# Release and completion signalling of PSUM banks 4 and 5 on the Vector engine in the attention phase, with the matching SP waits

A Trainium2 kernel in raw Bass, reviewed for correctness before it was run.

## The reference

~~~python
import numpy as np
import jax
import jax.numpy as jnp
def _softmax(x, axis=-1):
    return jax.nn.softmax(x, axis=axis)
def _gelu(x):
    return jax.nn.gelu(x, approximate=True)
def _silu(x):
    return jax.nn.silu(x)
def _sigmoid(x):
    return jax.nn.sigmoid(x)
def _layernorm(x, axis=-1, eps=1e-05):
    m = jnp.mean(x, axis=axis, keepdims=True)
    v = jnp.var(x, axis=axis, keepdims=True)
    return (x - m) / jnp.sqrt(v + eps)
def _scatter_add(tgt, idx, src, axis=0):
    return tgt.at[idx].add(src)
def _segment_sum(src, seg, n):
    return jax.ops.segment_sum(src, seg, n)
kernel_name = 'mk_flamingo_gated_d1_seqx_r2_73ea10'
def setup_inputs(seed: int=0):
    np.random.seed(seed)
    _w = jnp.asarray
    def _rec_inputs():
        import jax
        import jax.numpy as jnp
        _rk = jax.random.key(seed)
        x = 2.818e-05 + 1 * jax.random.normal(jax.random.fold_in(_rk, 1), (4, 1024, 512), jnp.float32)
        _lenS = 1024 - jax.random.randint(jax.random.fold_in(_rk, 7), (4,), 0, max(1, 1024 // 4) + 1, jnp.int32)
        _lenS2 = 1024 - jax.random.randint(jax.random.fold_in(_rk, 8), (4,), 0, max(1, 1024 // 4) + 1, jnp.int32)
        _ctx_2048P = jax.random.normal(jax.random.fold_in(_rk, 11), (4, 16, 1024), jnp.float32)
        _ctx_2048c = jax.random.dirichlet(jax.random.fold_in(_rk, 511), 0.3 * jnp.ones((16,), jnp.float32), (4, 1024))
        _ctx_2048t = jnp.einsum('bsk,bkd->bsd', _ctx_2048c, _ctx_2048P)
        _ctx_2048t = _ctx_2048t * jax.lax.rsqrt(jnp.mean(jnp.square(_ctx_2048t)) + 1e-12) * 0.953939
        ctx_2048 = -0.000125008 + 0.999885 * (_ctx_2048t + 0.3 * jax.random.normal(jax.random.fold_in(_rk, 611), (4, 1024, 1024), jnp.float32))
        _validS = jnp.arange(1024)[None, :] < _lenS[:, None]
        _validS2 = jnp.arange(1024)[None, :] < _lenS2[:, None]
        _causal = jnp.tril(jnp.ones((1024, 1024), dtype=bool))
        mask_BxS2_fk1 = jnp.where(jnp.broadcast_to(_validS2[:, :], (4, 1024)), 1.0, 0.0).astype(jnp.float32)
        _g = jax.random.normal(jax.random.fold_in(_rk, 9001), (2, 1), jnp.float32)
        _g = jnp.sign(_g) * jnp.maximum(jnp.abs(_g), 1.0) + (_g == 0) * 1.0
        g_xattn = _g[0]
        g_ffn = _g[1]
        return (x, ctx_2048, mask_BxS2_fk1, g_xattn, g_ffn)
    x, ctx_2048, mask_BxS2_fk1, g_xattn, g_ffn = _rec_inputs()
    def _L0_xattn_setup():
        import jax, jax.numpy as jnp
        import numpy as np
        B, S, T = (32, 256, 256)
        SRC_SIZE, TGT_SIZE, OUT_SIZE, NUM_HEAD = (1024, 512, 512, 8)
        HEAD_DIM = OUT_SIZE // NUM_HEAD
        key = jax.random.key(seed)
        ks = jax.random.split(key, 12)
        src = jax.random.normal(ks[0], (B, S, SRC_SIZE), dtype=jnp.float32)
        tgt = jax.random.normal(ks[1], (B, T, TGT_SIZE), dtype=jnp.float32)
        src_mask = (jax.random.uniform(ks[2], (B, S)) > 0.3).astype(jnp.float32)
        src_mask = src_mask.at[:, 0].set(1.0)
        tgt_mask = (jax.random.uniform(ks[3], (B, T)) > 0.3).astype(jnp.float32)
        tgt_mask = tgt_mask.at[:, 0].set(1.0)
        def lin(k, out_f, in_f):
            return jax.random.normal(k, (out_f, in_f), dtype=jnp.float32) / np.sqrt(in_f)
        W_src = lin(ks[4], 2 * OUT_SIZE, SRC_SIZE)
        b_src = jnp.zeros((2 * OUT_SIZE,), jnp.float32)
        W_tgt = lin(ks[5], OUT_SIZE, TGT_SIZE)
        b_tgt = jnp.zeros((OUT_SIZE,), jnp.float32)
        W_out = lin(ks[6], OUT_SIZE, OUT_SIZE + TGT_SIZE)
        b_out = jnp.zeros((OUT_SIZE,), jnp.float32)
        return {'src': src, 'tgt': tgt, 'src_mask': src_mask, 'tgt_mask': tgt_mask, 'W_src': W_src, 'b_src': b_src, 'W_tgt': W_tgt, 'b_tgt': b_tgt, 'W_out': W_out, 'b_out': b_out}
    _L0_xattn_all = _L0_xattn_setup()
    _L0_xattn_in = {k: v for k, v in _L0_xattn_all.items() if k in ('W_src', 'b_src', 'W_tgt', 'b_tgt', 'W_out', 'b_out')}
    del _L0_xattn_all
    def _L0_ffn_setup():
        import jax, jax.numpy as jnp
        import numpy as np
        B, S, D_MODEL, D_HIDDEN = (4, 1024, 512, 2048)
        def act_quant(x):
            scale = 127.0 / jnp.clip(jnp.max(jnp.abs(x), axis=-1, keepdims=True), 1e-05)
            return jnp.clip(jnp.round(x * scale), -128, 127) / scale
        def weight_quant(w):
            scale = 1.0 / jnp.clip(jnp.mean(jnp.abs(w)), 1e-05)
            return jnp.clip(jnp.round(w * scale), -1, 1) / scale
        def bit_linear(x, w):
            xq = x + jax.lax.stop_gradient(act_quant(x) - x)
            wq = w + jax.lax.stop_gradient(weight_quant(w) - w)
            return jnp.einsum('bsd,hd->bsh', xq, wq)
        def depthwise_conv1d(x_bcl, w, b):
            y = jax.lax.conv_general_dilated(x_bcl, w, window_strides=(1,), padding=[(1, 1)], dimension_numbers=('NCH', 'OIH', 'NCH'), feature_group_count=x_bcl.shape[1])
            return y + b[None, :, None]
        key = jax.random.key(seed)
        ks = jax.random.split(key, 5)
        lim1 = 1.0 / np.sqrt(D_MODEL)
        lim2 = 1.0 / np.sqrt(D_HIDDEN)
        limc = 1.0 / np.sqrt(3.0)
        return {'x': jax.random.normal(ks[0], (B, S, D_MODEL), dtype=jnp.float32), 'w1': jax.random.uniform(ks[1], (D_HIDDEN, D_MODEL), jnp.float32, -lim1, lim1), 'conv_w': jax.random.uniform(ks[2], (D_HIDDEN, 1, 3), jnp.float32, -limc, limc), 'conv_b': jax.random.uniform(ks[3], (D_HIDDEN,), jnp.float32, -limc, limc), 'w2': jax.random.uniform(ks[4], (D_MODEL, D_HIDDEN), jnp.float32, -lim2, lim2)}
    _L0_ffn_all = _L0_ffn_setup()
    _L0_ffn_in = {k: v for k, v in _L0_ffn_all.items() if k in ('w1', 'conv_w', 'conv_b', 'w2')}
    del _L0_ffn_all
    return {'x': x, 'ctx_2048': ctx_2048, 'mask_BxS2_fk1': mask_BxS2_fk1, 'g_xattn': g_xattn, 'g_ffn': g_ffn, 'L0_xattn_W_src': _L0_xattn_in['W_src'], 'L0_xattn_b_src': _L0_xattn_in['b_src'], 'L0_xattn_W_tgt': _L0_xattn_in['W_tgt'], 'L0_xattn_b_tgt': _L0_xattn_in['b_tgt'], 'L0_xattn_W_out': _L0_xattn_in['W_out'], 'L0_xattn_b_out': _L0_xattn_in['b_out'], 'L0_ffn_w1': _L0_ffn_in['w1'], 'L0_ffn_conv_w': _L0_ffn_in['conv_w'], 'L0_ffn_conv_b': _L0_ffn_in['conv_b'], 'L0_ffn_w2': _L0_ffn_in['w2']}
def reference(x, ctx_2048, mask_BxS2_fk1, g_xattn, g_ffn, L0_xattn_W_src, L0_xattn_b_src, L0_xattn_W_tgt, L0_xattn_b_tgt, L0_xattn_W_out, L0_xattn_b_out, L0_ffn_w1, L0_ffn_conv_w, L0_ffn_conv_b, L0_ffn_w2):
    import jax
    import jax.numpy as jnp
    def _L0_xattn_ref(src, tgt, src_mask, tgt_mask, W_src, b_src, W_tgt, b_tgt, W_out, b_out):
        import jax, jax.numpy as jnp
        import numpy as np
        B, S, T = (32, 256, 256)
        SRC_SIZE, TGT_SIZE, OUT_SIZE, NUM_HEAD = (1024, 512, 512, 8)
        HEAD_DIM = OUT_SIZE // NUM_HEAD
        b, s, _ = src.shape
        t = tgt.shape[1]
        src_trans = jnp.einsum('bsf,of->bso', src, W_src) + b_src
        tgt_trans = jnp.einsum('btf,of->bto', tgt, W_tgt) + b_tgt
        src_trans = src_trans * src_mask[:, :, None]
        tgt_trans = tgt_trans * tgt_mask[:, :, None]
        src_key, src_val = jnp.split(src_trans, 2, axis=2)
        k = src_key.reshape(b, s, NUM_HEAD, HEAD_DIM)
        v = src_val.reshape(b, s, NUM_HEAD, HEAD_DIM)
        q = tgt_trans.reshape(b, t, NUM_HEAD, HEAD_DIM)
        scores = jnp.einsum('bthd,bshd->bhts', q, k) / np.sqrt(HEAD_DIM)
        scores = jnp.where(src_mask[:, None, None, :] == 0, -jnp.inf, scores)
        attn = jax.nn.softmax(scores, axis=-1)
        tgt_update = jnp.einsum('bhts,bshd->bthd', attn, v).reshape(b, t, OUT_SIZE)
        cat_tgt = jnp.concatenate([tgt, tgt_update], axis=2)
        return jnp.einsum('btf,of->bto', cat_tgt, W_out) + b_out
    def _L0_ffn_ref(x, w1, conv_w, conv_b, w2):
        import jax, jax.numpy as jnp
        import numpy as np
        B, S, D_MODEL, D_HIDDEN = (4, 1024, 512, 2048)
        def act_quant(x):
            scale = 127.0 / jnp.clip(jnp.max(jnp.abs(x), axis=-1, keepdims=True), 1e-05)
            return jnp.clip(jnp.round(x * scale), -128, 127) / scale
        def weight_quant(w):
            scale = 1.0 / jnp.clip(jnp.mean(jnp.abs(w)), 1e-05)
            return jnp.clip(jnp.round(w * scale), -1, 1) / scale
        def bit_linear(x, w):
            xq = x + jax.lax.stop_gradient(act_quant(x) - x)
            wq = w + jax.lax.stop_gradient(weight_quant(w) - w)
            return jnp.einsum('bsd,hd->bsh', xq, wq)
        def depthwise_conv1d(x_bcl, w, b):
            y = jax.lax.conv_general_dilated(x_bcl, w, window_strides=(1,), padding=[(1, 1)], dimension_numbers=('NCH', 'OIH', 'NCH'), feature_group_count=x_bcl.shape[1])
            return y + b[None, :, None]
        h = bit_linear(x, w1)
        h = depthwise_conv1d(h.transpose(0, 2, 1), conv_w, conv_b)
        h = h.transpose(0, 2, 1)
        h = jax.nn.silu(h)
        return bit_linear(h, w2)
    x = x + jnp.tanh(g_xattn[0]) * _L0_xattn_ref(ctx_2048, _layernorm(x, axis=-1), mask_BxS2_fk1, mask_BxS2_fk1, L0_xattn_W_src, L0_xattn_b_src, L0_xattn_W_tgt, L0_xattn_b_tgt, L0_xattn_W_out, L0_xattn_b_out)
    x = x + jnp.tanh(g_ffn[0]) * _L0_ffn_ref(_layernorm(x, axis=-1), L0_ffn_w1, L0_ffn_conv_w, L0_ffn_conv_b, L0_ffn_w2)
    return x
_drawn_inputs = setup_inputs
def setup_inputs(seed=0):
    import zlib
    import numpy as np
    out = dict(_drawn_inputs(seed))
    spreads = {'L0_xattn_b_src': (0.0, 0.1), 'L0_xattn_b_tgt': (0.0, 0.8), 'L0_xattn_b_out': (0.0, 0.1)}
    factors = {}
    for name, (base, spread) in spreads.items():
        noise = np.random.default_rng([zlib.crc32(name.encode()), seed]).standard_normal(out[name].shape)
        drawn = base * np.exp(spread * noise) if base else spread * noise
        out[name] = jnp.asarray(drawn.astype(out[name].dtype))
    for name, factor in factors.items():
        out[name] = (out[name] * factor).astype(out[name].dtype)
    return out
~~~

## The kernel before

This version failed with a data race:

~~~text
PsumBankConflict: PSUM bank conflict (core 0): PE WRITE(ps) and the earlier DVE READ(ps) both use PSUM bank 4, partitions 0-31, and nothing orders them: the earlier instruction is DVE instruction #568 and engine PE is only synchronized with DVE instructions through #567. Two engines may not access one 2048-byte PSUM bank within the same 32-partition quadrant at the same time, reads included and whether or not their bytes overlap (here partitions 0-15 on DVE and 0-127 on PE): the bank is one single-ported RAM per partition and the hardware does not arbitrate. On trn2 the NEFF runs to completion and NRT reports TRAINIUM_NC_ERROR_TYPE_PSUM_COLLISION (NRT_EXEC_COMPLETED_WITH_ERR, code 1004), a colliding read can return corrupted data and a colliding Activation or DVE write is mostly dropped; measured for every pairing of a PE write, an Activation read or write and a DVE read or write in one block, clean across quadrants and across banks. Order the two with a semaphore wait, or put them on different banks. (neuron-cc's scheduler fences such pairs, in a pass concourse does not run; Tile serializes the accesses to each PSUM bank.)
Prior Instruction I-5023 : DVE TensorTensor wait:S[dve_inv]>=1 out=[dt.float32r@mt_104_set+128:[[256, 16], [1, 128]]] in=[dt.float32@ps_set+2048:[[4096, 16], [1, 128]], dt.float32@mt_104_set:[[256, 16], [1, 128]]] op=AluOpType.subtract  update:S[dve_mt]++1
[cut]
~~~

Parts that the change does not touch are left out, as marked.

~~~python
from contextlib import ExitStack
import concourse.bass as bass
from concourse import mybir
F32 = mybir.dt.float32
F32R = mybir.dt.float32r
BF16 = mybir.dt.bfloat16
ALU = mybir.AluOpType
ACT = mybir.ActivationFunctionType
AX = mybir.AxisListType
P = 128
B, S, D, SRC = 4, 1024, 512, 1024
H, HD = 8, 64
HID = 2048
NT = S // P
KD, KS, KH = D // P, SRC // P, HID // P
CH = 512
NCH = B * S // CH
CT = CH // P
PAIRS = H // 2
MAGIC = 12582912.0
MASKED = -(2.0 ** 120)
LN_EPS = 1e-5
ds = bass.ds
NP = 6
def flamingo_gated_block(nc, x, ctxT, mask, mask_cols, g_x, g_f, wsT, bk_cols, b_v, wtT, bq_cols, woT, b_out,
                         w1T, conv_w, conv_b, w2T, ident_d, sum_d, ones_d, out):
    kd = nc.dram_tensor("k_split", (B * PAIRS, 2, P, S), F32).ap()
    qd = nc.dram_tensor("q_split", (B * PAIRS, 2, P, S), F32).ap()
    vd = nc.dram_tensor("v_full", (B * S, D), F32).ap()
    md = nc.dram_tensor("row_max", (B * PAIRS, 16, 2, P), F32).ap()
    base_d = nc.dram_tensor("base", (B * S, D), F32).ap()
    x2_d = nc.dram_tensor("x2", (B * S, D), F32).ap()
    w1q_d = nc.dram_tensor("w1_ternary", (D, HID), BF16).ap()
    w2q_d = nc.dram_tensor("w2_ternary", (HID, D), BF16).ap()
    with ExitStack() as ctx:
# ... lines 36 to 43 left out
        def sem(name):
            return ctx.enter_context(nc.semaphore(name))
        ps = ctx.enter_context(nc.psum_tensor("ps", [P, 8, 512], F32))
# ... lines 47 to 64 left out
        PERSIST = used["at"]
        wsh = sb("wsh", [P, KS, 2 * D], F32R)
        wsl = sb("wsl", [P, KS, 2 * D], F32R)
        WSTAGE = used["at"]
# ... lines 69 to 74 left out
        TOP_AB = used["at"]
# ... lines 76 to 87 left out
        TOP_A = used["at"]
        CRAW = (229344 - 4 * KS * CH) // 32 * 32
# ... lines 90 to 94 left out
        CHL = used["at"]
        chl = sb("chl", [P, 2, KS, CH], F32R)
        CHUNK_END = used["at"]
# ... lines 98 to 107 left out
        TOP_W = used["at"]
        SLOT = 4 * KS * CH
        VV = CHL + 4 * KD * CH
# ... lines 111 to 123 left out
        mcol = sb("mcol", [P, NCH * CT], F32)
        mt = sb("mt", [16, 2, P], F32R)
        zr = sb("zr", [P, 16], F32)
        assert used["at"] <= CHL + SLOT
        used["at"] = CHL + SLOT
        bx = sb("bx", [P, NT, D], F32)
        XN = used["at"]
# ... lines 131 to 140 left out
        D_SMALL = XN + 4 * NT * D + 8 * S
# ... lines 142 to 144 left out
        DIAG = used["at"]
# ... lines 146 to 199 left out
        pe_wsum = sem("pe_wsum")
        sp_craw = sem("sp_craw")
        sp_maskk = sem("sp_maskk")
        sp_wraw2 = sem("sp_wraw2")
        sp_k_out = [sem(f"sp_k_out{i}") for i in range(2)]
        sp_v_out = [sem(f"sp_v_out{i}") for i in range(2)]
        sp_wq_out = sem("sp_wq_out")
        sp_bconst = sem("sp_bconst")
        act_ch = sem("act_ch")
        dve_cl = sem("dve_cl")
        dve_b = sem("dve_b")
        act_b = sem("act_b")
        pe_bk = sem("pe_bk")
        pe_bv = sem("pe_bv")
        sp_qk = [sem(f"sp_qk{i}") for i in range(3)]
        sp_lo = [sem(f"sp_lo{i}") for i in range(2)]
        sp_vv = [sem(f"sp_vv{i}") for i in range(2)]
        sp_mrow = [sem(f"sp_mrow{i}") for i in range(2)]
        sp_mcol = sem("sp_mcol")
        sp_max_out = sem("sp_max_out")
        sp_maug = [sem(f"sp_maug{i}") for i in range(2)]
        sp_bx = sem("sp_bx")
        sp_x2_out = sem("sp_x2_out")
        sp_ffw = sem("sp_ffw")
        pool_zero = sem("pool_zero")
        pool_acc = sem("pool_acc")
        dve_mbias = sem("dve_mbias")
        dve_free4 = sem("dve_free4")
        dve_free5 = sem("dve_free5")
        dve_nm = sem("dve_nm")
        dve_mt = sem("dve_mt")
        dve_inv = sem("dve_inv")
        dve_un = sem("dve_un")
        dve_ul = sem("dve_ul")
        dve_x2 = sem("dve_x2")
        act_p = sem("act_p")
        act_uh = sem("act_uh")
        pe_mx = sem("pe_mx")
        pe_mt = sem("pe_mt")
        pe_st = sem("pe_st")
        pe_pv = sem("pe_pv")
        pe_z = sem("pe_z")
        pe_y = sem("pe_y")
        sp_xn_in = sem("sp_xn_in")
        sp_x2_in = sem("sp_x2_in")
        sp_out = sem("sp_out")
        sp_tick = sem("sp_tick")
        dve_tick = sem("dve_tick")
        dve_ln = sem("dve_ln")
        act_ln = sem("act_ln")
        dve_d = sem("dve_d")
        act_d = sem("act_d")
        pe_xt = sem("pe_xt")
        pe_row = sem("pe_row")
        pe_h = sem("pe_h")
        pool_tap = sem("pool_tap")
        pe_ct = sem("pe_ct")
        pe_ht = sem("pe_ht")
        pe_o = sem("pe_o")
        block = ctx.enter_context(nc.Block())
        AF_DVE = {name: i + 1 for i, name in enumerate([f"stat{j}" for j in range(CT)] + [f"aggr{j}" for j in range(CT)] + ["rstd"]
                                                       + [f"ln{j}" for j in range(CT)])}
        AF_DVE_N = len(AF_DVE)
        A_DVE = {}
        n = 0
# ... lines 265 to 269 left out
        A_DVE_N = n
        A_ACT = {name: i + 1 for i, name in enumerate([f"th{k}" for k in range(KD)] + [f"qh{m}" for m in range(PAIRS)])}
        A_ACT_N = len(A_ACT)
        B_DVE = {}
# ... lines 274 to 279 left out
        B_DVE_N = n
        B_ACT = {name: i + 1 for i, name in enumerate([f"kh{m}" for m in range(PAIRS)]
                                                      + [f"vh{j}" for j in range(CT)])}
        B_ACT_N = len(B_ACT)
        NG, UNITS, LEAD = B * PAIRS, 16 * B * PAIRS, 22
        LAST = 2 * NG - 1
        ZBLK = {4 * blk + 6: blk for blk in range(LAST)} | {4 * LAST + 5: LAST}
        TURNS = {8 * g - 3: g for g in range(1, NG)}
        YS = {32 * (b + 1) + i: [(b, i)] for b in range(B - 1) for i in range(NT)}
        for i, s in enumerate((128, 128, 129, 129, 132, 132, 133, 133)):
            YS.setdefault(s, []).append((B - 1, i))
        MACROS = 134
        use4, use5, inv = {}, {}, {}
        for n in range(LEAD):
            use4["a", n], use5["b", n] = len(use4), len(use5)
            if n == 15:
                use4["t", 0] = len(use4)
                inv["row", 0] = 1
        for s in range(MACROS):
            for n in (2 * s + LEAD, 2 * s + LEAD + 1):
                if n < UNITS:
                    use4["a", n], use5["b", n] = len(use4), len(use5)
            if s - 1 in ZBLK:
                inv["r", ZBLK[s - 1]] = len(inv) + 1
                inv["t", ZBLK[s - 1]] = len(inv) + 1
            if s in TURNS:
                use4["t", TURNS[s]] = len(use4)
                inv["row", TURNS[s]] = len(inv) + 1
            if s in ZBLK:
                use4["z", ZBLK[s]] = len(use4)
            for b, i in YS.get(s, ()):
                use5["y", b, i] = len(use5)
        def added(u):
            return 7 * (u // NT) + max(1, u % NT)
        def counts(names):
            return {name: i + 1 for i, name in enumerate(names)}, len(names)
        LN_DVE, LN_DVE_N = counts([f"stat{i}" for i in range(NT)] + [f"aggr{i}" for i in range(NT)] + ["rstd"]
# ... lines 317 to 319 left out
        LN_ACT, LN_ACT_N = counts(["std", "row"] + [f"xT{i}" for i in range(NT // 2)])
        D_DVE, D_DVE_N = counts(["g0", "g1"]
# ... lines 322 to 326 left out
        D_ACT, D_ACT_N = counts(["c1_0", "c2_0", "c1_1", "c2_1"]
# ... lines 328 to 345 left out
        N_SPLIT = len(splits)
        N_FAST = 4
        POOL_B, POOL_ALL = 2 * KS, 2 * (N_SPLIT - N_FAST)
# ... lines 349 to 352 left out
        def _(sp):
# ... lines 354 to 399 left out
                    if c:
                        sp.wait_ge(dve_a, (c - 1) * A_DVE_N + A_DVE[f"q{PAIRS - 1}"])
                    a_loads(b, half)
                    for _ in range(2):
                        if nxt[0] < N_SPLIT:
                            load_split(nxt[0])
                            nxt[0] += 1
                    a_stores(b, half)
                    if c + 2 < NCH:
                        load_x(c + 2, half)
                    sp.dma_start(base_d[ds(c * CH, CH), :].rearrange("(j p) d -> p j d", p=P), lna[:]).then_inc(sp_base_out, 16)
            def load_craw(b, half):
                sp.dma_start(craw[:], ctxT[ds(b, 1), :, half * CH:(half + 1) * CH].rearrange("a (k p) s -> p (a k) s", p=P)).then_inc(sp_craw, 16)
            def load_maskb(b, half):
                sp.dma_start(maskb[:], mask[ds(b, 1), half * CH:(half + 1) * CH].broadcast_to([P, CH])).then_inc(sp_maskk, 16)
            def load_wraw(c):
                for i, src in enumerate((w1_flat, w2_flat)):
                    sp.dma_start(wraw[:, i, :], src[ds(c * P, P), :]).then_inc(sp_wraw2, 16)
            def load_qk(g):
                sp.dma_start(qh[g % 3][:].bitcast(F32), qd[g, 0]).then_inc(sp_qk[g % 3], 16)
                sp.dma_start(kh[g % 3][:].bitcast(F32), kd[g, 0]).then_inc(sp_qk[g % 3], 16)
            def load_lo(g):
                sp.dma_start(ql[:, g % 2, :].bitcast(F32), qd[g, 1]).then_inc(sp_lo[g % 2], 16)
                sp.dma_start(kl[:, g % 2, :].bitcast(F32), kd[g, 1]).then_inc(sp_lo[g % 2], 16)
            def load_vv(g):
                b, m = g // PAIRS, g % PAIRS
                sp.dma_start(vv[:, g % 2], vd[b * S:(b + 1) * S, m * P:(m + 1) * P].rearrange("(j p) d -> p j d", p=P)).then_inc(sp_vv[g % 2], 16)
            def load_mrow(b):
                sp.dma_start(mbias[:, b % 2, :], mask[b:b + 1, :].broadcast_to([P, S])).then_inc(sp_mrow[b % 2], 16)
            def max_rows(g):
                sp.wait_ge(dve_mt, g + 1)
                sp.dma_start(md[g], mt[:].bitcast(F32)).then_inc(sp_max_out, 16)
                sp.wait_ge(sp_max_out, 16 * (g + 1))
                for e in range(2):
                    sp.dma_start(maug[64 * e:64 * e + 2, g % 2, :].bitcast(F32).rearrange("w (i t) -> w i t", t=P),
                                 md[g, 8 * e:8 * e + 8].rearrange("i w t -> w i t")).then_inc(sp_maug[g % 2], 16)
            def b_chunk(b, half, last):
                c = b * 2 + half
                if not last:
                    sp.wait_ge(dve_cl, c * KS + 2 * KS)
                    sp.sem_inc(sp_tick, 1)
                    load_craw(b + 1, half)
                for m in range(PAIRS):
                    sl = m % 2
                    sp.wait_ge(act_b, c * B_ACT_N + B_ACT[f"kh{m}"])
                    sp.sem_inc(sp_tick, 1)
                    sp.wait_ge(dve_b, c * B_DVE_N + B_DVE[f"kl{m}"])
                    sp.sem_inc(sp_tick, 1)
                    for w, t in ((0, kqh), (1, kql)):
                        sp.dma_start(kd[ds(b * PAIRS + m, 1), w, :, half * CH:(half + 1) * CH].rearrange("a p s -> (a p) s"),
                                     t[:, sl, :].bitcast(F32)).then_inc(sp_k_out[sl], 16)
                if not (last and half):
                    load_maskb(b + half, 1 - half)
                for j in range(CT):
                    sp.wait_ge(act_b, c * B_ACT_N + B_ACT[f"vh{j}"])
                    sp.sem_inc(sp_tick, 1)
                    sp.dma_start(vd[ds(c * CH + j * P, P), :], vst[:, j % 2, :]).then_inc(sp_v_out[j % 2], 16)
                sp.wait_ge(dve_b, c * B_DVE_N + B_DVE["wb1"])
                sp.sem_inc(sp_tick, 1)
                for i, dst in enumerate((w1q_flat, w2q_flat)):
                    sp.dma_start(dst[ds(c * P, P), :], wtb[:, i, :]).then_inc(sp_wq_out, 16)
# ... lines 461 to 470 left out
            for sl in range(2):
                sp.sem_inc(sp_v_out[sl], 16)
            sp.wait_ge(dve_cl, KS)
            load_craw(0, 1)
            with sp.Fori(0, B - 1) as b:
                for half in range(2):
                    b_chunk(b, half, False)
            b_chunk(B - 1, 0, True)
            for sl in range(2):
                sp.wait_ge(sp_q_out[sl], 32 + 64 * NCH)
                sp.wait_ge(sp_k_out[sl], 32 + 64 * (NCH - 1))
            sp.wait_ge(dve_cl, NCH * KS)
            load_qk(0)
            load_qk(1)
            b_chunk(B - 1, 1, True)
            for sl in range(2):
                sp.wait_ge(sp_k_out[sl], 32 + 64 * NCH)
                sp.wait_ge(sp_v_out[sl], 16 + 32 * NCH)
            sp.wait_ge(sp_wq_out, 16 + 32 * NCH)
            sp.wait_ge(pe_bv, NCH * CT + 8)
            sp.wait_ge(dve_b, NCH * B_DVE_N)
            load_mrow(0)
            sp.dma_start(mcol[:], mask_cols).then_inc(sp_mcol, 16)
            load_lo(0)
            load_vv(0)
            sp.dma_start(bx[:], base_d[0:S, :].rearrange("(j p) d -> p j d", p=P)).then_inc(sp_bx, 16)
            sp.dma_start(w1q[:], w1q_d.rearrange("(k p) o -> p k o", p=P)).then_inc(sp_ffw, 16)
            sp.dma_start(w2q[:], w2q_d.rearrange("(k p) o -> p k o", p=P)).then_inc(sp_ffw, 16)
            sp.wait_ge(pool_zero, 4)
            max_rows(0)
            def store_x2(b):
                sp.wait_ge(dve_x2, (b + 1) * NT)
                sp.dma_start(x2_d[b * S:(b + 1) * S, :].rearrange("(j p) d -> p j d", p=P), bx[:]).then_inc(sp_x2_out, 16)
            def load_xn(b):
                sp.dma_start(xn[:], x2_d[ds(b * S, S), :].rearrange("(j p) d -> p j d", p=P)).then_inc(sp_xn_in, 16)
            for g in range(NG):
                b = g // PAIRS
                if g:
                    sp.wait_ge(pe_st, 16 * g)
                if g + 2 < NG:
                    load_qk(g + 2)
                if g + 1 < NG:
                    load_lo(g + 1)
                    if g:
                        sp.wait_ge(pe_pv, 16 * g)
                    load_vv(g + 1)
                if g % PAIRS == 0 and b + 1 < B:
                    if b:
                        sp.wait_ge(dve_free5, use5["b", 64 * b - 1] + 1)
                        sp.wait_ge(dve_free4, use4["a", 64 * b - 1] + 1)
                    load_mrow(b + 1)
                if g % PAIRS == 1 and b:
                    store_x2(b - 1)
                    sp.wait_ge(sp_x2_out, 16 * b)
                    sp.dma_start(bx[:], base_d[b * S:(b + 1) * S, :].rearrange("(j p) d -> p j d", p=P)).then_inc(sp_bx, 16)
                if g + 1 < NG:
                    max_rows(g + 1)
            sp.wait_ge(pe_st, 16 * NG)
            load_xn(0)
            store_x2(B - 1)
            sp.wait_ge(sp_x2_out, 16 * B)
            def store_load(b):
                sp.wait_ge(sp_out, 16 * b + 16)
                sp.sem_inc(sp_tick, 1)
                sp.dma_start(x2[:], x2_d[ds(b * S, S), :].rearrange("(j p) d -> p j d", p=P)).then_inc(sp_x2_in, 16)
            def store(b):
                sp.wait_ge(dve_d, b * D_DVE_N + D_DVE_N)
                sp.sem_inc(sp_tick, 1)
                sp.dma_start(out[ds(b * S, S), :].rearrange("(j p) d -> p j d", p=P), x2[:]).then_inc(sp_out, 16)
            sp.sem_inc(sp_out, 16)
            with sp.Fori(0, B - 1) as b:
                store_load(b)
                sp.wait_ge(dve_ln, b * LN_DVE_N + LN_DVE_N)
                sp.sem_inc(sp_tick, 1)
                load_xn(b + 1)
                store(b)
# ... lines 547 to 550 left out
        def _(pool):
            for i in range(N_FAST, N_SPLIT):
# ... lines 553 to 555 left out
                pool.wait_ge(pool_split, 2 * (i - N_FAST) + 1)
                nc.gpsimd.tensor_tensor(lo, stage(i, hi), hi.bitcast(F32), ALU.subtract).then_inc(pool_split, 1)
            pool.wait_ge(dve_b, NCH * B_DVE_N)
            pool.wait_ge(pe_bv, NCH * CT + 8)
# ... lines 560 to 570 left out
            for blk in range(2 * NG):
                for j in range(1, NT):
# ... lines 573 to 577 left out
                    else:
                        pool.wait_ge(pool_acc, 7 * blk + j - 1)
                        first = acc[:, blk % 2, :]
                    nc.gpsimd.tensor_tensor(acc[:, blk % 2, :], first, pr[:, (8 * blk + j) % NP, :], ALU.add).then_inc(pool_acc, 1)
            with pool.Fori(0, B) as b:
                for j in range(KH):
                    pool.wait_ge(act_d, b * D_ACT_N + D_ACT[f"c2_{j}"])
                    nc.gpsimd.tensor_tensor(h[j % 3], h[j % 3], last_tap[j % 2][:], ALU.add).then_inc(pool_tap, 1)
        def c_act(act):
            def exp(u):
# ... lines 588 to 608 left out
        def _(act):
# ... lines 610 to 638 left out
            for sl in range(2):
                act.sem_inc(sp_q_out[sl], 32)
            a_chunk(0, True, False)
            with act.Fori(1, NCH - 1) as c:
# ... lines 643 to 665 left out
            for sl in range(2):
                act.sem_inc(sp_k_out[sl], 32)
            act.wait_ge(pe_ab, NCH * CT + CT)
            act.wait_ge(sp_base_out, 16 * NCH + 16)
# ... lines 670 to 749 left out
        def ln_steps(dve, b):
# ... lines 751 to 756 left out
            def aggregate():
                for i in range(NT):
                    done(f"stat{i}")
                    dve.sem_inc(dve_tick, 1)
                    dve.bn_aggr(mv2[:, i, :], st2[:, i, :]).then_inc(dve_ln, 1)
            def normal():
# ... lines 763 to 765 left out
                for i in range(NT):
                    dve.tensor_scalar(xn[:, i, :], xn[:, i, :], mv2[:, i, 0:1], rs2[:, 1, i:i + 1], ALU.subtract, ALU.mult).then_inc(dve_ln, 1)
            def maxes(i0):
                for i in range(i0, i0 + 4):
                    done(f"ln{i}")
                    dve.tensor_reduce(amax[:, i:i + 1], xn[:, i, :], AX.X, ALU.max, apply_absolute_value=True).then_inc(dve_ln, 1)
            def scales():
# ... lines 773 to 776 left out
                done("rec")
                dve.tensor_scalar(asc[:], asc[:], 127.0, None, ALU.mult).then_inc(dve_ln, 1)
                dve.tensor_scalar(adq[:], amax[:], deq1, None, ALU.mult).then_inc(dve_ln, 1)
                done("adq")
                dve.tensor_tensor(diag[:], ident[:].unsqueeze(1).broadcast_to([P, NT, P]),
                                  adq[:].unsqueeze(2).broadcast_to([P, NT, P]), ALU.mult).then_inc(dve_ln, 1)
            def integers(i0):
                for i in range(i0, i0 + 4):
                    dve.tensor_scalar(xn[:, i, :], xn[:, i, :], asc[:, i:i + 1], MAGIC, ALU.mult, ALU.add).then_inc(dve_ln, 1)
                    done(f"xr{i}")
                    dve.tensor_scalar(xi[:, i, :], xn[:, i, :], MAGIC, None, ALU.subtract).then_inc(dve_ln, 1)
            return [lambda: stats(0), lambda: stats(4), aggregate, normal, lambda: maxes(0),
                    lambda: (maxes(4), scales()), lambda: integers(0), lambda: integers(4)]
        def c_dve(dve):
            def tops(n):
                g, i, kk = n // 16, n % 16 // 2, n % 2
                b = g // PAIRS
                if n % 64 == 0 and b:
                    bias(b)
                for e, free, use in ((0, dve_free4, use4["a", n]), (1, dve_free5, use5["b", n])):
                    dve.wait_ge(pe_mx, n + 1)
                    c = (8 * e + i) * 2 + kk
                    dve.tensor_tensor_reduce(out=junk[:, e, :], in0=ps[:, 4 + e, :], in1=mbias[:, b % 2, kk * CH:(kk + 1) * CH], scale=-1.0,
                                             scalar=3.0e38, op0=ALU.add, op1=ALU.min, accum_out=nmv[:, c:c + 1]).then_inc(free, 1)
                if n % 16 == 15:
                    dve.wait_ge(dve_free4, use4["a", n] + 1)
                    dve.wait_ge(dve_free5, use5["b", n] + 1)
                    if g:
                        dve.wait_ge(pe_mt, g)
                    dve.tensor_reduce(nmt[:, 0:16], nmv[:].rearrange("p (c k) -> p c k", k=2), AX.X, ALU.min).then_inc(dve_nm, 1)
            def bias(b):
                dve.wait_ge(sp_mrow[b % 2], 16 * (b // 2 + 1))
                dve.tensor_scalar(mbias[:, b % 2, :], mbias[:, b % 2, :], 0.0, MASKED, ALU.is_equal, ALU.mult).then_inc(dve_mbias, 1)
                dve.wait_ge(dve_mbias, b + 1 + (b > 0))
            def rows(g):
                dve.wait_ge(pe_mt, g + 1)
                if g:
                    dve.wait_ge(sp_max_out, 16 * g)
                dve.tensor_copy(mt[:, 0, :], ps[0:16, 4, 0:P]).then_inc(dve_inv, 1)
                dve.wait_ge(dve_inv, inv["row", g])
                dve.tensor_tensor(mt[:, 1, :], ps[0:16, 4, 0:P], mt[:, 0, :].bitcast(F32), ALU.subtract).then_inc(dve_mt, 1)
                dve.sem_inc(dve_free4, 1)
            def sums(blk):
                dve.wait_ge(pe_z, blk + 1)
                dve.transpose(zt[:], ps[:, 4, :]).then_inc(dve_free4, 1)
            def inverse(blk):
                dve.wait_ge(dve_free4, use4["z", blk] + 1)
                dve.reciprocal(zr[:], zt[:].rearrange("p (a r) -> p a r", r=32)[:, :, 0]).then_inc(dve_inv, 1)
                dve.wait_ge(dve_inv, inv["r", blk])
                dve.transpose(rb[:].rearrange("p (a r) -> p a r", r=32), zr[:].unsqueeze(2).broadcast_to([P, 16, 32])).then_inc(dve_inv, 1)
            def normal(blk):
                dve.wait_ge(dve_inv, inv["t", blk])
                dve.wait_ge(pe_pv, 8 * blk + 8)
                if blk >= 2:
                    dve.wait_ge(dve_ul, blk - 1)
                dve.tensor_tensor(un[:, blk % 2, :], ps[:, 6 + blk % 2, :], rb[:], ALU.mult).then_inc(dve_un, 1)
            def lower(blk):
                m, t = blk % 8 // 2, blk % 2
                dve.wait_ge(act_uh, blk + 1)
                dve.tensor_tensor(ul[:, m, t * CH:(t + 1) * CH], un[:, blk % 2, :], uh[:, m, t * CH:(t + 1) * CH].bitcast(F32),
                                  ALU.subtract).then_inc(dve_ul, 1)
            def finish(b, i):
                if i == 0:
                    dve.wait_ge(sp_bx, 16 * (b + 1))
                dve.wait_ge(pe_y, b * NT + i + 1)
                dve.scalar_tensor_tensor(out=bx[:, i, :], in0=ps[:, 5, :], scalar=gate_x, in1=bx[:, i, :],
                                         op0=ALU.mult, op1=ALU.add).then_inc(dve_x2, 1)
                dve.sem_inc(dve_free5, 1)
            bias(0)
            dve.wait_ge(sp_mcol, 16)
            dve.tensor_scalar(mcol[:], mcol[:], 0.0, MASKED, ALU.is_equal, ALU.mult).then_inc(dve_mbias, 1)
            dve.wait_ge(pool_zero, 4)
            for n in range(16):
                tops(n)
            rows(0)
            for n in range(16, LEAD):
                tops(n)
            for s in range(MACROS):
                for a in range(2):
                    n = 2 * s + LEAD + a
                    if n < UNITS:
                        tops(n)
                    if s - 1 in ZBLK:
                        if a == 0:
                            inverse(ZBLK[s - 1])
                        else:
                            normal(ZBLK[s - 1])
                    if a == 0 and s - 2 in ZBLK:
                        lower(ZBLK[s - 2])
                if s in TURNS:
                    rows(TURNS[s])
                if s in ZBLK:
                    sums(ZBLK[s])
                for b, i in YS.get(s, ()):
                    finish(b, i)
        @block.vector
        def _(dve):
            dve.memset(eps, LN_EPS).then_inc(dve_const, 1)
            def norm(b, slot):
# ... lines 876 to 880 left out
                for j in range(CT):
                    dve.wait_ge(dve_af, fn + AF_DVE[f"stat{j}"])
                    dve.sem_inc(dve_tick, 1)
                    dve.bn_aggr(mv[:, j, :], stats[:, j, :]).then_inc(dve_af, 1)
                dve.wait_ge(act_std, c + 1)
# ... lines 886 to 889 left out
                for j in range(CT):
                    dve.tensor_scalar(lna[:, j, :], xa[:, slot, j, :], mv[:, j, 0:1], rstd[:, 1, j:j + 1],
                                      ALU.subtract, ALU.mult).then_inc(dve_af, 1)
            def weight_lo(i):
                dve.wait_ge(act_wh, i + 1)
                dve.tensor_tensor(splits[i][2], stage(i, splits[i][1]), splits[i][1].bitcast(F32), ALU.subtract).then_inc(dve_wl, 1)
            def a_chunk(b, slot, first, last):
                c = b * 2 + slot
                dn, an = c * A_DVE_N, c * A_ACT_N
                for k in range(KD):
                    dve.wait_ge(act_a, an + A_ACT[f"th{k}"])
                    dve.tensor_tensor(ltl[:, k, :], ps[:, k, :], lth[:, k, :].bitcast(F32), ALU.subtract).then_inc(dve_a, 1)
                if first:
                    for i in range(N_FAST // 2, N_FAST):
                        weight_lo(i)
                    dve.wait_ge(act_const, 1)
                    dve.wait_ge(sp_const, 128)
                    dve.tensor_scalar(bo[:], bo[:], gate_x, None, ALU.mult).then_inc(dve_const, 1)
                    dve.wait_ge(dve_const, 2)
                for j in range(CT):
                    dve.tensor_tensor(xa[:, slot, j, :], xa[:, slot, j, :], bo[:], ALU.add).then_inc(dve_a, 1)
                if not last:
                    norm(b + slot, 1 - slot)
                dve.wait_ge(sp_wraw, c * 32 + 32)
                for i in range(2):
                    dve.tensor_reduce(wabs[:, i, ds(c, 1)], wraw[:, i, :], AX.X, ALU.add,
                                      apply_absolute_value=True).then_inc(dve_a, 1)
                dve.wait_ge(sp_maska, c * 16 + 16)
                for m in range(PAIRS):
# ... lines 919 to 921 left out
                    dve.scalar_tensor_tensor(out=kq[:, m % 2, :], in0=ps[:, 4 + m, :], scalar=bq[:, m:m + 1], in1=maskb[:],
                                             op0=ALU.add, op1=ALU.mult).then_inc(dve_a, 1)
                    dve.wait_ge(act_a, an + A_ACT[f"qh{m}"])
                    dve.wait_ge(dve_a, dn + A_DVE[f"q{m}"])
                    dve.tensor_tensor(kql[:, m % 2, :], kq[:, m % 2, :], kqh[:, m % 2, :].bitcast(F32), ALU.subtract).then_inc(dve_a, 1)
                if not last:
                    dve.wait_ge(pe_at, c * KD + 2 * KD)
                for j in range(CT):
                    dve.wait_ge(pe_ab, c * CT + CT + j + 1)
                    dve.wait_ge(dve_a, dn + A_DVE[f"xb{j}"])
                    dve.scalar_tensor_tensor(out=lna[:, j, :], in0=ps[:, 4 + j, :], scalar=gate_x, in1=xa[:, slot, j, :],
                                             op0=ALU.mult, op1=ALU.add).then_inc(dve_a, 1)
            dve.sem_inc(sp_base_out, 16)
            norm(0, 0)
            for i in range(N_FAST // 2):
# ... lines 937 to 942 left out
            for slot in range(2):
                a_chunk(B - 1, slot, False, slot == 1)
            dve.sem_inc(sp_wq_out, 16)
            def split_lo(c, slot):
                for k in range(KS):
                    dve.wait_ge(act_ch, c * KS + k + 1)
                    dve.tensor_tensor(chl[:, slot, k, :], craw[:, k, :], chh[:, slot, k, :].bitcast(F32), ALU.subtract).then_inc(dve_cl, 1)
            def b_chunk(b, half, last):
                c = b * 2 + half
# ... lines 952 to 955 left out
                for m in range(PAIRS):
# ... lines 957 to 959 left out
                    dve.scalar_tensor_tensor(out=kq[:, m % 2, :], in0=ps[:, m, :], scalar=bk[:, m:m + 1], in1=maskb[:],
                                             op0=ALU.add, op1=ALU.mult).then_inc(dve_b, 1)
                    dve.wait_ge(act_b, an + B_ACT[f"kh{m}"])
                    dve.wait_ge(dve_b, dn + B_DVE[f"k{m}"])
                    dve.tensor_tensor(kql[:, m % 2, :], kq[:, m % 2, :], kqh[:, m % 2, :].bitcast(F32), ALU.subtract).then_inc(dve_b, 1)
                for j in range(CT):
                    dve.wait_ge(pe_bv, c * CT + 8 + j + 1)
                    if j:
                        dve.wait_ge(act_b, an + B_ACT[f"vh{j - 1}"])
                    dve.tensor_tensor(vf[:], ps[:, 4 + j, :], bv[:], ALU.add).then_inc(dve_b, 1)
                    if j % 2 == 0:
                        ternary(c, j // 2)
            def ternary(c, i):
                if i == 0:
                    dve.wait_ge(sp_wraw2, c * 32 + 32)
                    dve.wait_ge(sp_wq_out, c * 32 + 16)
                dve.tensor_scalar(wraw[:, i, :], wraw[:, i, :], wscale[:, i:i + 1], MAGIC, ALU.mult, ALU.add).then_inc(dve_b, 1)
                dve.wait_ge(dve_b, c * B_DVE_N + B_DVE[f"wr{i}"])
                dve.tensor_scalar(wraw[:, i, :], wraw[:, i, :], MAGIC + 1.0, MAGIC - 1.0, ALU.min, ALU.max).then_inc(dve_b, 1)
                dve.wait_ge(dve_b, c * B_DVE_N + B_DVE[f"wc{i}"])
                dve.tensor_scalar(wtb[:, i, :], wraw[:, i, :], MAGIC, None, ALU.subtract).then_inc(dve_b, 1)
            dve.wait_ge(dve_a, NCH * A_DVE_N)
            split_lo(0, 0)
            N = 1.0 / (D * HID)
            dve.tensor_reduce(wmean, wabs[:], AX.X, ALU.add).then_inc(dve_const, 1)
            dve.wait_ge(pe_wsum, 1)
            dve.tensor_scalar(wmean, ps[:, 7, 0:2], N, 1e-5, ALU.mult, ALU.max).then_inc(dve_const, 1)
            dve.wait_ge(dve_const, 4)
            dve.reciprocal(wscale, wmean).then_inc(dve_const, 1)
            dve.tensor_scalar(deq1, wmean[:, 0:1], 1.0 / 127.0, None, ALU.mult).then_inc(dve_const, 1)
            dve.tensor_scalar(deq2, wmean[:, 1:2], gate_f, 1.0 / 127.0, ALU.mult, ALU.mult).then_inc(dve_const, 1)
            dve.wait_ge(dve_const, 7)
            dve.wait_ge(sp_bconst, 32)
# ... lines 993 to 998 left out
            def ffn(b, nxt):
# ... lines 1000 to 1002 left out
                def scaled(j):
# ... lines 1004 to 1006 left out
                    dve.tensor_tensor(gp[:, j % 3, 1:S + 1], ps[:, 2 * (j % 2):2 * (j % 2) + 2, :].rearrange("p a t -> p (a t)"),
                                      row[:], ALU.mult).then_inc(dve_d, 1)
                def biggest(j):
                    dve.wait_ge(act_d, an + D_ACT[f"silu{j}"])
                    dve.tensor_reduce(hmax[:, j, :], hT[:, :, j * P:(j + 1) * P], AX.X, ALU.max, apply_absolute_value=True).then_inc(dve_d, 1)
                def round_up(i):
                    if i == 0:
                        for cols in (slice(0, HID // 2), slice(HID // 2, HID)):
                            dve.tensor_scalar(hT[:, 0, cols], hT[:, 0, cols], hsc[:, 0:1], MAGIC, ALU.mult, ALU.add).then_inc(dve_d, 1)
                        return
                    dve.tensor_scalar(hT[:, i, :], hT[:, i, :], hsc[:, i:i + 1], MAGIC, ALU.mult, ALU.add).then_inc(dve_d, 1)
                dve.wait_ge(act_ln, b * LN_ACT_N + LN_ACT["row"])
                scaled(0)
                scaled(1)
                for j in range(KH):
# ... lines 1022 to 1024 left out
                    dve.scalar_tensor_tensor(out=h[j % 3], in0=gp[:, j % 3, 0:S], scalar=convw[:, j, 0:1], in1=h[j % 3],
                                             op0=ALU.mult, op1=ALU.add).then_inc(dve_d, 1)
                    if j >= 2:
                        biggest(j - 2)
# ... lines 1029 to 1036 left out
                done("hrec")
                dve.tensor_scalar(hsc[:], hsc[:], 127.0, None, ALU.mult).then_inc(dve_d, 1)
                dve.tensor_scalar(hdq[:], hm[:], deq2, None, ALU.mult).then_inc(dve_d, 1)
                done("hdq")
                for i in range(3):
# ... lines 1042 to 1046 left out
                for i in range(NT):
# ... lines 1048 to 1052 left out
                    dve.scalar_tensor_tensor(out=x2[:, i, :], in0=ps[:, i % 2, :], scalar=hdq[:, i:i + 1], in1=x2[:, i, :],
                                             op0=ALU.mult, op1=ALU.add).then_inc(dve_d, 1)
            for step in ln_steps(dve, 0):
                step()
# ... lines 1057 to 1074 left out
        def c_pe(pe):
# ... lines 1076 to 1111 left out
            def rows(g):
                pe.wait_ge(dve_nm, g + 1)
                pe.wait_ge(dve_free4, use4["t", g])
                pe.transpose(ps[:, 4, 0:P], nmt[:], ident[:]).then_inc(pe_mt, 1)
            def sums(blk):
                pe.wait_ge(pool_acc, 7 * (blk + 1))
                pe.wait_ge(dve_free4, use4["z", blk])
                for e in range(2):
                    last = pe.matmul(ps[64 * e:64 * e + 64, 4, :], ones[:, 0:HD], acc[:, blk % 2, e * CH:(e + 1) * CH], start=True, stop=True)
                last.then_inc(pe_z, 1)
            def project(b, i):
                pe.wait_ge(dve_ul, 8 * b + 7 + i // 4)
                pe.wait_ge(dve_free5, use5["y", b, i])
                split_mm(pe, ps[:, 5, :], lambda k: (uh[:, k, i * P:(i + 1) * P], ul[:, k, i * P:(i + 1) * P]),
                         lambda k: (wo2h[:, k, :], wo2l[:, k, :]), KD).then_inc(pe_y, 1)
# ... lines 1127 to 1290 left out
_INS = ["x", "ctxT", "mask", "mask_cols", "g_x", "g_f", "wsT", "bk_cols", "b_v", "wtT", "bq_cols", "woT", "b_out",
        "w1T", "conv_w", "conv_b", "w2T", "ident", "sumid", "ones"]
def kernel(**inputs):
# ... lines 1294 to 1324 left out
    for name in _INS:
        v = np.ascontiguousarray(arrays[name])
        feed[f"in_{name}"] = v
        args.append(nc.dram_tensor(f"in_{name}", v.shape, mybir.dt.from_np(v.dtype), kind="ExternalInput").ap())
    out = nc.dram_tensor("out_0", (B * S, D), F32, kind="ExternalOutput").ap()
# ... lines 1330 to 1333 left out
~~~

## The change

The attention phase shares PSUM banks 4 and 5 between score maxima, row-max transposes, softmax sums and the output projection, and hands them back to the PE through `dve_free4` and `dve_free5`. The change makes the last Vector instruction that reads the bank carry the release itself, in `rows` and in `finish`, in place of a separate `sem_inc` behind it. The data-ready semaphores `dve_mt` and `dve_x2` are dropped. SP instead waits for the matching position in the bank-use sequence, taken from `use4["t", g]` and `use5["y", b, NT - 1]`.

~~~diff
--- before.py
+++ after.py
@@ -226,13 +226,11 @@
         dve_mbias = sem("dve_mbias")
         dve_free4 = sem("dve_free4")
         dve_free5 = sem("dve_free5")
         dve_nm = sem("dve_nm")
-        dve_mt = sem("dve_mt")
         dve_inv = sem("dve_inv")
         dve_un = sem("dve_un")
         dve_ul = sem("dve_ul")
-        dve_x2 = sem("dve_x2")
         act_p = sem("act_p")
         act_uh = sem("act_uh")
         pe_mx = sem("pe_mx")
         pe_mt = sem("pe_mt")
@@ -426,9 +424,9 @@
                 sp.dma_start(vv[:, g % 2], vd[b * S:(b + 1) * S, m * P:(m + 1) * P].rearrange("(j p) d -> p j d", p=P)).then_inc(sp_vv[g % 2], 16)
             def load_mrow(b):
                 sp.dma_start(mbias[:, b % 2, :], mask[b:b + 1, :].broadcast_to([P, S])).then_inc(sp_mrow[b % 2], 16)
             def max_rows(g):
-                sp.wait_ge(dve_mt, g + 1)
+                sp.wait_ge(dve_free4, use4["t", g] + 1)
                 sp.dma_start(md[g], mt[:].bitcast(F32)).then_inc(sp_max_out, 16)
                 sp.wait_ge(sp_max_out, 16 * (g + 1))
                 for e in range(2):
                     sp.dma_start(maug[64 * e:64 * e + 2, g % 2, :].bitcast(F32).rearrange("w (i t) -> w i t", t=P),
@@ -498,9 +496,9 @@
             sp.dma_start(w2q[:], w2q_d.rearrange("(k p) o -> p k o", p=P)).then_inc(sp_ffw, 16)
             sp.wait_ge(pool_zero, 4)
             max_rows(0)
             def store_x2(b):
-                sp.wait_ge(dve_x2, (b + 1) * NT)
+                sp.wait_ge(dve_free5, use5["y", b, NT - 1] + 1)
                 sp.dma_start(x2_d[b * S:(b + 1) * S, :].rearrange("(j p) d -> p j d", p=P), bx[:]).then_inc(sp_x2_out, 16)
             def load_xn(b):
                 sp.dma_start(xn[:], x2_d[ds(b * S, S), :].rearrange("(j p) d -> p j d", p=P)).then_inc(sp_xn_in, 16)
             for g in range(NG):
@@ -813,10 +811,9 @@
                 if g:
                     dve.wait_ge(sp_max_out, 16 * g)
                 dve.tensor_copy(mt[:, 0, :], ps[0:16, 4, 0:P]).then_inc(dve_inv, 1)
                 dve.wait_ge(dve_inv, inv["row", g])
-                dve.tensor_tensor(mt[:, 1, :], ps[0:16, 4, 0:P], mt[:, 0, :].bitcast(F32), ALU.subtract).then_inc(dve_mt, 1)
-                dve.sem_inc(dve_free4, 1)
+                dve.tensor_tensor(mt[:, 1, :], ps[0:16, 4, 0:P], mt[:, 0, :].bitcast(F32), ALU.subtract).then_inc(dve_free4, 1)
             def sums(blk):
                 dve.wait_ge(pe_z, blk + 1)
                 dve.transpose(zt[:], ps[:, 4, :]).then_inc(dve_free4, 1)
             def inverse(blk):
@@ -839,10 +836,9 @@
                 if i == 0:
                     dve.wait_ge(sp_bx, 16 * (b + 1))
                 dve.wait_ge(pe_y, b * NT + i + 1)
                 dve.scalar_tensor_tensor(out=bx[:, i, :], in0=ps[:, 5, :], scalar=gate_x, in1=bx[:, i, :],
-                                         op0=ALU.mult, op1=ALU.add).then_inc(dve_x2, 1)
-                dve.sem_inc(dve_free5, 1)
+                                         op0=ALU.mult, op1=ALU.add).then_inc(dve_free5, 1)
             bias(0)
             dve.wait_ge(sp_mcol, 16)
             dve.tensor_scalar(mcol[:], mcol[:], 0.0, MASKED, ALU.is_equal, ALU.mult).then_inc(dve_mbias, 1)
             dve.wait_ge(pool_zero, 4)
~~~

## The check

The check is the build for the chip, then a run in the instruction-level simulator with its race detector on. The run must end, and the outputs must be finite and agree with the reference within bounds. The ways it can end:

A. it passes
B. a data race: two accesses to the same memory (SBUF, PSUM or DRAM) that nothing orders, a PSUM bank conflict among them
C. a semaphore race: a wait that different increments can meet, or an increment or clear that is not ordered with a wait and can change what the wait sees
D. deadlock or hang: instructions wait on each other for ever, whether the build finds the cycle, the simulator stops, or the run times out
E. NaN or inf turns up in an output or on the way
F. wrong values: finite, but they differ from the reference by more than the check allows
G. a read of memory that was never written or still holds another tile's data, or an access out of bounds
H. the build refuses the kernel: no space, an operand or instruction that the hardware rules do not allow, or a check of the builder such as low-precision accumulation
I. the chip stops the program with an error

## The review, before the run

**The reported race.** In the old `rows(g)`, the subtract reading `ps[0:16, 4, 0:P]` signalled `dve_mt`, and `dve.sem_inc(dve_free4, 1)` followed. That increment runs on the sequencer, which waits only for dispatch, so it could release bank 4 while the subtract was still reading. The Trainium skill's PSUM page gives the same rule: attach the increment to the engine instruction. Now the subtract carries `.then_inc(dve_free4, 1)`. `finish` had the same fault on bank 5 and gets the same cure. No release of either bank by `sem_inc` is left in the Vector code of this phase.

**Counts on `dve_free4`.**
- The table order is a0..a15, t0, a16..a21, then per macro two `a`, `t` if `s in TURNS`, and `z` if `s in ZBLK`.
- The Vector stream issues `tops`, `rows`, `sums` in that order, with one increment each.
- The total is 256 + 16 + 32 = 304. The value of t0 is 16, so `max_rows(0)` waits for 17, which is exactly the subtract of `rows(0)`.
- Keys `("t", g)` exist for g = 0..15, since the last turn is at s = 117, below 134.

**Counts on `dve_free5`.**
- One `b` per unit and one `y` per `finish`, placed after the macro's `tops` in both table and code.
- For b < 3, `YS` places the eight tiles at 32(b+1)..32(b+1)+7. For b = 3 they fall at 128, 129, 132 and 133. Tile 7 is last each time, so `use5["y", b, NT - 1] + 1` covers all eight writes of `bx`.
- Both semaphores are incremented by the Vector engine only, so no other increment can meet these waits.

**`mt`.** The subtract waits for the copy through `inv["row", g]`, so its completion covers both halves before the DMA to `md[g]`. `rows(g)` waits for `sp_max_out` 16·g before overwriting. Safe.

**`inv` counts.** `row`, `r` and `t` follow the issue order: `inverse` in the first half of the macro, `rows` after both halves. Safe.

**`maug`.** `max_rows(g + 2)` is issued after `pe_st` reaches 16(g+1), so group g has been consumed. Safe.

**`bx`.** It is stored after the last `finish`, reloaded after `sp_x2_out`, and read after `sp_bx`. Safe.

**`ul` and `uh`.** `project(b, i)` waits for 8b+7+i//4, matching `lower(8b+6)` at macro 32b+32 and `lower(8b+7)` at 32b+36 (131 for b = 3). The next batch's `lower` comes after `finish(b, 7)`. Safe.

**`un`, `zt`, `zr`, `rb`.** Each is ordered through `dve_ul`, `dve_inv`, or `act_uh` followed by the next block's waits. Safe.

**Deadlock.** SP iteration g can pass at about macro 8g (`pe_pv`). It then needs `rows(g + 1)` at 8g+5, before group g+1 starts at 8g+8. `store_x2(b-1)` needs macro 32b+7 and is reached near 32b+8. The new waits name the same instructions as the old ones, so no cycle is added.

**Least trust.** The last run stopped at `rows(0)`, so everything later is unproved, including the hidden PE and ACT bodies and the feed-forward phase.
- The weakest visible spot is `nmv`. For some g ≥ 1, `tops(16g + 16)` writes column 0 behind the `tensor_reduce` that reads all 32 columns, with no semaphore between them. Both are Vector instructions and this is a write after a read in one FIFO queue. The hazard the Trainium skill's VectorE page measures is read-after-write, and those places do carry waits.
- A leftover use of `dve_mt` or `dve_x2` in the hidden lines would stop the build. Every shown use has been replaced.

**Numerics and layout.** No arithmetic, shape or address changes. The block transposes in `sums` and `inverse` give `rb[p, 32a+r] = 1/Z[32a+r]`, which is right.

Chances: A 63, B 17, C 4, D 4, E 1, F 5, G 2, H 3, I 1.

Forecast: A

## The result

The version failed with a data race.

~~~text
RaceCondition: Single-core race (core 0)
WRITE(nmv_102) without proper synchronization with prior op READ(nmv_102) which is DVE instruction #633, but this WRITE is only synchronized with DVE instructions through #632.
Prior Instruction I-5091 : DVE TensorReduce wait:S[pe_mt]>=1 out=[dt.float32@nmt_116_set:[[128, 128], [1, 16]]] in=[dt.float32@nmv_102_set:[[32, 128], [2, 16], [1, 2]]] op=AluOpType.min axis=AxisListType.X  update:S[dve_nm]++1
Current Instruction I-5093 : DVE TENSOR_TENSOR_REDUCE_ADD_MIN wait:S[pe_mx]>=33 out=[dt.bfloat16@junk_115_set:[[1024, 128], [1, 512]], dt.float32@nmv_102_set:[[32, 128], [1, 1]]] in=[dt.float32@ps_set+2048:[[4096, 128], [1, 512]], dt.float32@mbias_99_set:[[2048, 128], [1, 512]], 300000000000000000000000000000000000000, -1] isa_opcode=174 verify=True op_name=TENSOR_TENSOR_REDUCE_ADD_MIN rd1_en=True subdim=0 shape=CustomDveShape.TTSS imm2=0.0 row=1 perf_max=0 stateful=False 
~~~

## The repair

A later version passed the same check. Against the failing version:

~~~diff
--- before.py
+++ after.py
@@ -785,18 +785,20 @@
                     dve.tensor_scalar(xi[:, i, :], xn[:, i, :], MAGIC, None, ALU.subtract).then_inc(dve_ln, 1)
             return [lambda: stats(0), lambda: stats(4), aggregate, normal, lambda: maxes(0),
                     lambda: (maxes(4), scales()), lambda: integers(0), lambda: integers(4)]
         def c_dve(dve):
             def tops(n):
                 g, i, kk = n // 16, n % 16 // 2, n % 2
                 b = g // PAIRS
                 if n % 64 == 0 and b:
                     bias(b)
+                if n % 16 == 0 and g:
+                    dve.wait_ge(dve_nm, g)
                 for e, free, use in ((0, dve_free4, use4["a", n]), (1, dve_free5, use5["b", n])):
                     dve.wait_ge(pe_mx, n + 1)
                     c = (8 * e + i) * 2 + kk
                     dve.tensor_tensor_reduce(out=junk[:, e, :], in0=ps[:, 4 + e, :], in1=mbias[:, b % 2, kk * CH:(kk + 1) * CH], scale=-1.0,
                                              scalar=3.0e38, op0=ALU.add, op1=ALU.min, accum_out=nmv[:, c:c + 1]).then_inc(free, 1)
                 if n % 16 == 15:
                     dve.wait_ge(dve_free4, use4["a", n] + 1)
                     dve.wait_ge(dve_free5, use5["b", n] + 1)
                     if g:
~~~

## Why

**Fault.** The faulty place is the reuse of `nmv` from one group of score tiles to the next. In `tops(n)` each of the 16 units of a group writes two columns of `nmv` through `accum_out=nmv[:, c:c + 1]`. At `n % 16 == 15` one `dve.tensor_reduce(nmt[:, 0:16], nmv[:]...)` reads all 32 columns and signals `dve_nm`. There is only one `nmv`, so the next group's first unit overwrites column 0. In the failing version the Vector engine never waits for `dve_nm` before doing so.

**Which trip.**
- The write carries `wait:S[pe_mx]>=33`. The code has `dve.wait_ge(pe_mx, n + 1)`, so n = 32, the first unit of group 2. Its input is bank 4 and its accumulator output is column 0, so this is the `e = 0` half.
- The read carries `wait:S[pe_mt]>=1`. The code has `dve.wait_ge(pe_mt, g)` under `if g:`, so it is the reduce of group 1, at n = 31.
- In macro s the units are 2s+22 and 2s+23, so unit 31 is the second of macro 4 and unit 32 the first of macro 5.
- Macro 4 has no `rows`, `sums` or `finish`, and no inverse or normal step, so the Vector stream goes straight from the reduce to `tops(32)`.

**What was ordered.** Before the reduce, the waits on `dve_free4` and `dve_free5` cover every write of the group, the last unit's included. That fits "synchronized with DVE instructions through #632", with the reduce being #633. The `pe_mx` wait before the write does not extend the order to the reduce.

**Why group 0 escaped.** `rows(0)` stands between `tops(15)` and `tops(16)`. It waits for `pe_mt` at 1, and the PE transpose that signals it waits for `dve_nm` at 1. The reduce of group 0 is therefore known complete before `tops(16)`. For g from 1 to 14, `TURNS` puts `rows(g)` at the end of macro 8g−3, after `tops(16g + 16)` at the start of that macro.

**Relation to the change.** The change touched neither `nmv` nor `dve_nm`. The wait was already missing in the version before. That run stopped earlier, at a PE write to bank 4 that conflicted with the subtract of `rows(0)`, as that subtract's `wait:S[dve_inv]>=1` shows. With that conflict gone, the run reached this one.

**Repair.** The added lines are `if n % 16 == 0 and g:` and `dve.wait_ge(dve_nm, g)`. The reduce is the only increment of `dve_nm` shown, one per group. At n = 32 the wait asks for 2, which is met exactly when the reduce of group 1 has completed. At n = 16 it asks for 1, which `rows(0)` already implied. The wait names an earlier Vector instruction, and the later version passed the whole check, so it creates no deadlock. It is a real ordering edge and not a way round the checker. The diff contains nothing else, and the new release signals from the earlier change stay as they were.

**Not settled.** The runs do not show which of the later group boundaries would also have been reported, since the detector stopped at the first. At the start of a batch, `bias(b)` waits on a later Vector instruction, and whether the checker would have taken that as enough is not run.

## On a chip

No run shown is on a chip, and no skill page measures a Vector write overtaking an earlier Vector read. The Trainium skill's VectorE page reports stale data only for a read after a write without a semaphore. In the code, the write of column 0 is the minimum over a 512-element row, issued behind a reduce that reads 32 elements, so harm looks unlikely but nothing shown rules it out.

## The review in hindsight

The review found the exact pair, and rightly left out g = 0: "`tops(16g + 16)` writes column 0 behind the `tensor_reduce` that reads all 32 columns, with no semaphore between them." It then closed the suspicion with "this is a write after a read in one FIFO queue" and forecast A, leaving B at 17. The unchecked assumption was that queue order on one engine satisfies the race detector for a write after a read.

The code argued against that before any run. In `normal(blk)`, `if blk >= 2: dve.wait_ge(dve_ul, blk - 1)` makes a Vector write of `un` wait for the Vector read in `lower(blk - 2)`. That is the same hazard on the same engine with an explicit wait, and the review itself listed `un` among the buffers ordered through `dve_ul`, `dve_inv` or `act_uh`. `nmv` had no counterpart.

The counts for `dve_free4` and `dve_free5` held. The run passed `rows(0)`, and the passing version keeps those lines.

## What to carry to other kernels

In hand-synchronised code, treat a buffer that one engine reads in one instruction and rewrites in a later one as needing a wait that covers the reader's completion, or an explicit drain, between them: this race detector rejected a write after a read on one queue. For each buffer slot, double-buffered ones included, look for the wait between the last read of one use and the first write of the next use of that slot, and check steady-state trips apart from the prologue, where another step may order them by chance. When an earlier run stopped at its first race, later code is unproved, so a correct fix of that race may only uncover the next.
